# A change to a kernel

A Trainium2 kernel in raw Bass for eight cores. Each change is traced through the code before it is run; then its result is given, and at the end why.

## The inputs

From the reference program:

~~~python
kernel_name = 'mk_decoder_postln_d2_seqx_r8_bf7d46'
~~~

The reference program's inputs, by name, type and shape, before any split over the cores:

~~~text
x: float32 [32, 128, 128]
ctx_1024: float32 [32, 128, 128]
fside_BxSx4_0: float32 [32, 128, 4]
L0_attn_Wq: float32 [128, 128]
L0_attn_bq: float32 [128]
L0_attn_Wk: float32 [32, 128]
L0_attn_bk: float32 [32]
L0_attn_Wv: float32 [32, 128]
L0_attn_bv: float32 [32]
L0_attn_Wo: float32 [128, 128]
L0_attn_bo: float32 [128]
L0_xattn_Wq: float32 [128, 1024]
L0_xattn_Wk: float32 [128, 1024]
L0_xattn_Wv: float32 [128, 1024]
L0_xattn_Wo: float32 [1024, 128]
L0_ffn_switch_w: float32 [128, 8]
L0_ffn_switch_b: float32 [8]
L0_ffn_w1: float32 [8, 128, 512]
L0_ffn_b1: float32 [8, 512]
L0_ffn_w2: float32 [8, 512, 128]
L0_ffn_b2: float32 [8, 128]
L1_attn_w_qkv: float32 [3072, 128]
L1_attn_w_out: float32 [128, 1024]
L1_attn_b_out: float32 [128]
L1_xattn_Wq: float32 [1024, 128]
L1_xattn_bq: float32 [1024]
L1_xattn_Wk: float32 [1024, 128]
L1_xattn_bk: float32 [1024]
L1_xattn_Wv: float32 [1024, 128]
L1_xattn_bv: float32 [1024]
L1_xattn_Wo: float32 [128, 1024]
L1_xattn_bo: float32 [128]
L1_xattn_Wg: float32 [16, 8]
L1_xattn_bg: float32 [16]
L1_ffn_router_w: float32 [128, 8]
L1_ffn_router_b: float32 [8]
L1_ffn_w1: float32 [8, 128, 512]
L1_ffn_b1: float32 [8, 512]
L1_ffn_w2: float32 [8, 512, 128]
L1_ffn_b2: float32 [8, 128]
~~~

## The kernel

This version passes the check below. Parts that the changes do not touch are left out, as marked.

~~~python
from contextlib import ExitStack
import numpy as np
import concourse.bass as bass
from concourse import mybir
F32 = mybir.dt.float32
BF16 = mybir.dt.bfloat16
I32 = mybir.dt.int32
NO_SIGN = 0x7FFFFFFF
ALU = mybir.AluOpType
ACT = mybir.ActivationFunctionType
AX = mybir.AxisListType
NCORES = 8
NB = 32 // NCORES
S = 128
D = 128
H = 16
G = 4
HG = H // G
E = 8
F = 512
FC = F // 128
HB = 2
HALVES = NB // HB
TB = HB * S
EPS = 1e-5
CLIP = 1e-6
NEG = -1e30
TWO_PI_HI = 6.28125
TWO_PI_LO = 2 * np.pi - 6.28125
MAGIC = 1.5 * 2.0 ** 23
ANGLE_MAX = 3.1415925
PREPARE_AT, INVERT_AT = (4, 0), (4, 3)
DISTANCE_AT, FLOOR_AT, LOG_AT = ((5, 0), (6, 0)), ((5, 1), (6, 1)), (6, 3)
DIFFERENCE_AT = ((8, 1), (8, 2))
ANGLE_AT = (((8, 3), (9, 0), (9, 1)), ((9, 2), (9, 3), (10, 0)))
BOUND_AT, SINE_AT = ((10, 1), (10, 2)), (11, 3)
SCHEDULE = (
    (("rope", -1),),
    (("rope", 0),),
    (("rope", 1),),
    (("rope", 2),),
    (("rope", 3), ("cross0", -1)),
    (("rope", 4), ("cross0", 0), ("geometry", 4)),
    (("rope", 5), ("cross0", 1), ("geometry", 5)),
    (("rope", 6), ("cross0", 2), ("geometry", 6)),
    (("cross0", 3), ("experts0", -1)),
    (("experts0", 0), ("cross0", 4), ("geometry", 8)),
    (("cross0", 5), ("experts0", 1), ("levels", -2), ("geometry", 9)),
    (("experts0", 2), ("levels", -1), ("cross1", -3), ("geometry", 10)),
    (("experts0", 3), ("geometry", 11), ("levels", 0)),
    (("levels", 1), ("cross1", -2)),
    (("levels", 2),),
    (("levels", 3), ("cross1", -1)),
    (("cross1", 0), ("levels", 4)),
    (("cross1", 1),),
    (("cross1", 2),),
    (("cross1", 3), ("experts1", -1)),
    (("experts1", 0), ("cross1", 4)),
    (("cross1", 5), ("experts1", 1)),
    (("experts1", 2),),
    (("experts1", 3),),
)
class Core:
    def __init__(self, nc, stack, dram):
        self.nc, self.stack, self.dram = nc, stack, dram
        self.sems = {}
        self.freed = {}
        self.started = self.sem("constants_set")
        self.stored = self.sem("outputs_stored")
        self.bank = [stack.enter_context(nc.psum_tensor(f"bank{i}", [128, 512], F32)) for i in range(8)]
        self.x_all = self.sb("x_all", [128, NB * D])
        self.xT_all = self.sb("xT_all", [128, NB * S])
        self.cT_all = self.sb("cT_all", [128, NB * S])
        self.logits_all = self.sb("logits_all", [128, NB * E])
        self.ident = self.sb("ident", [128, 128])
        self.half_power = self.sb("half_power", [128, HB])
        self.eps_tile = self.sb("eps_tile", [128, HB])
        self.zeros = self.sb("zeros", [128, 1])
        self.quarter_turn = self.sb("quarter_turn", [128, 1])
        self.half = self.sb("half", [128, 1])
        self.dve_mark = self.sb("dve_mark", [128, 1])
        self.att_wo = self.sb("att_wo", [128, H * 64 // 128, D])
        self.att_w = [self.sb(f"att_w{n}", [128, H * 64]) for n in "qkv"]
        self.late_mem = self.sb("late_mem", [128, 4 * H * 64])
        self.late_w = [self.late_mem[:, i * H * 64:(i + 1) * H * 64] for i in range(3)]
        self.late_wo = self.late_mem[:, 3 * H * 64:4 * H * 64].rearrange("p (c n) -> p c n", n=D)
        self.qT_mem = self.sb("qT_mem", [128, 2, 8 * 192])
        self.kT_mem = self.sb("kT_mem", [128, 2, 8 * 224])
        self.val_mem = self.sb("val_mem", [128, 2, H * 68])
        self.probs_mem = self.sb("probs_mem", [128, G, HG * S])
        self.ctx_mem = self.sb("ctx_mem", [128, 2, H, 64])
        self.ctxT_mem = self.sb("ctxT_mem", [128, 8, S])
        self.s_x = self.sem("x_loaded")
        self.s_ctx = self.sem("context_loaded")
        self.att_loaded = self.sem("att_weights_loaded")
        self.lev_loaded = self.sem("lev_weights_loaded")
        self.late_loaded = self.sem("late_weights_loaded")
    def sb(self, name, shape, dt=F32, stack=None):
        return (stack or self.stack).enter_context(self.nc.sbuf_tensor(name, shape, dt))
    def sem(self, name):
        if name not in self.sems:
            self.sems[name] = self.nc.alloc_semaphore(name)
        return self.sems[name]
    def wait_apart(self, v, sem, value):
        v.wait_ge(sem, value)
        v.tensor_copy(self.dve_mark[:, :], self.eps_tile[:, 0:1])
    def take_banks(self, rank, **of):
        self.freed[rank] = {int(name[4:]): told for name, told in of.items()}
        return self.freed, rank
def claim(engine, before, *banks):
    freed, rank = before
    for bank in banks:
        users = [r for r in range(rank) if bank in freed.get(r, ())]
        if users:
            engine.wait_ge(*freed[users[-1]][bank])
def broadcast_rows(ap, n):
    return bass.AP(tensor=ap.tensor, offset=ap.offset, ap=[[0, n]] + [list(p) for p in ap.ap])
class Geometry:
    NJ = 8
    PB = NB // 2
    K = 64
    W = NJ * S
    ANGLE_STEPS = 5 * PB
    def __init__(self, core, emb):
        NJ, PB, W = self.NJ, self.PB, self.W
        self.core, self.dram, self.emb = core, core.dram, emb
        used = 0
        def part(n):
            nonlocal used
            used += n
            return core.late_mem[:, used - n:used]
        self.pos = part(PB * W)
        BOXES = 2 * PB * (S + NJ)
        self.boxes = part(BOXES)
        used -= BOXES
        self.lo, self.hi, self.lo_j, self.hi_j = part(PB * S), part(PB * S), part(PB * NJ), part(PB * NJ)
        self.size, self.size_j = part(PB * S), part(PB * NJ)
        self.quarter_turn = core.quarter_turn
        self.sines, self.cosines = self.pos, core.late_mem[:, PB * W:2 * PB * W]
        self.turns = self.cosines[:, (PB - 1) * W:PB * W]
        self.s_in = core.sem("geo_boxes_loaded")
        self.s_pre = core.sem("geo_prepared")
        self.s_inv = core.sem("geo_sizes_inverted")
        self.s_dist = core.sem("geo_distance_step")
        self.s_floor = core.sem("geo_floor_step")
        self.s_log = core.sem("geo_logs_ready")
        self.s_diff = core.sem("geo_difference_ready")
        self.s_ang = core.sem("geo_angle_step")
        self.s_abs = core.sem("geo_abs_ready")
        self.s_feat = core.sem("geo_features_ready")
        self.s_out = core.sem("geo_stored")
    def load(self, sp):
        sp.dma_start(self.boxes, self.dram["boxes_wide"]).then_inc(self.s_in, 16)
    def store(self, sp):
        for trig, t in enumerate((self.sines, self.cosines)):
            sp.wait_ge(self.s_feat, trig + 1)
            sp.dma_start(self.emb[:, trig, :, :].rearrange("q p w -> p q w"),
                         t.rearrange("p (q w) -> p q w", q=self.PB)).then_inc(self.s_out, 16)
    def pair(self, t, q):
        return t[:, q * self.W:(q + 1) * self.W]
    def by_pairs(self, t, q, r0, r1):
        return self.pair(t, q)[r0:r1].rearrange("p (n m) -> p n m", n=self.NJ)
    def grid(self, t, q, r0, r1):
        return t[r0:r1, q * S:(q + 1) * S].rearrange("p (a n) -> p a n", a=1).broadcast_to([r1 - r0, self.NJ, S])
    def columns(self, t, q, r0, r1):
        return t[r0:r1, q * self.NJ:(q + 1) * self.NJ].rearrange("p (n a) -> p n a", a=1)\
            .broadcast_to([r1 - r0, self.NJ, S])
    def gpsimd(self, pool):
        K = self.K
        def prepare():
            lo, hi, lo_j, hi_j = self.lo, self.hi, self.lo_j, self.hi_j
            pool.wait_ge(self.s_in, 16)
            pool.tensor_tensor(self.size, hi, lo, ALU.subtract)
            pool.tensor_tensor(self.size_j, hi_j, lo_j, ALU.subtract).then_inc(self.s_pre, 1)
            pool.wait_ge(self.s_pre, 1)
            pool.tensor_scalar(self.size, self.size, 1.0, 1.0, ALU.mult, ALU.add)
            pool.tensor_scalar(self.size_j, self.size_j, 1.0, 1.0, ALU.mult, ALU.add).then_inc(self.s_pre, 1)
            pool.tensor_tensor(lo[0:K], lo[0:K], hi[0:K], ALU.add)
            pool.tensor_tensor(lo_j[0:K], lo_j[0:K], hi_j[0:K], ALU.add).then_inc(self.s_pre, 1)
            pool.wait_ge(self.s_pre, 3)
            pool.tensor_scalar(lo[0:K], lo[0:K], 0.5, 0.0, ALU.mult, ALU.add)
            pool.tensor_scalar(lo_j[0:K], lo_j[0:K], 0.5, 0.0, ALU.mult, ALU.add).then_inc(self.s_pre, 1)
        def quarter(k, g):
            if (k, g) == PREPARE_AT:
                prepare()
        return quarter
    def vector(self, v):
        K, pos = self.K, self.pos
        def distance(q):
            t = self.by_pairs(pos, q, 0, K)
            v.wait_ge(self.s_pre, 4)
            v.tensor_tensor(t, self.grid(self.lo, q, 0, K), self.columns(self.lo_j, q, 0, K), ALU.subtract)\
                .then_inc(self.s_dist, 1)
            v.wait_ge(self.s_inv, 1)
            v.wait_ge(self.s_dist, 2 * q + 1)
            v.tensor_tensor(t, t, self.grid(self.size, q, 0, K), ALU.mult).then_inc(self.s_dist, 1)
        def floor(q):
            t = self.pair(pos, q)[0:K]
            v.wait_ge(self.s_dist, 2 * q + 2)
            v.tensor_scalar(t.bitcast(I32), t.bitcast(I32), NO_SIGN, None, ALU.bitwise_and).then_inc(self.s_floor, 1)
            v.wait_ge(self.s_floor, 2 * q + 1)
            v.tensor_scalar(t, t, 0.001, None, ALU.max).then_inc(self.s_floor, 1)
        def difference(q):
            v.wait_ge(self.s_log, 1)
            v.tensor_tensor(self.by_pairs(pos, q, K, 128), self.grid(self.lo, q, K, 128),
                            self.columns(self.lo_j, q, K, 128), ALU.subtract).then_inc(self.s_diff, 1)
        def angle(q, part):
            t, m, n = self.pair(pos, q), self.turns, 5 * q
            if part == 0:
                v.wait_ge(self.s_log, 2)
                v.wait_ge(self.s_diff, q + 1)
                v.tensor_scalar(t, t, 100.0, None, ALU.mult).then_inc(self.s_ang, 1)
                v.wait_ge(self.s_ang, n + 1)
                v.tensor_scalar(m, t, float(1 / (2 * np.pi)), MAGIC, ALU.mult, ALU.add).then_inc(self.s_ang, 1)
            elif part == 1:
                v.wait_ge(self.s_ang, n + 2)
                v.tensor_scalar(m, m, MAGIC, None, ALU.subtract).then_inc(self.s_ang, 1)
                v.wait_ge(self.s_ang, n + 3)
                v.scalar_tensor_tensor(out=t, in0=m, scalar=-TWO_PI_HI, in1=t, op0=ALU.mult, op1=ALU.add)\
                    .then_inc(self.s_ang, 1)
            else:
                v.wait_ge(self.s_ang, n + 4)
                v.scalar_tensor_tensor(out=t, in0=m, scalar=-TWO_PI_LO, in1=t, op0=ALU.mult, op1=ALU.add)\
                    .then_inc(self.s_ang, 1)
        def bound(q):
            t = self.pair(pos, q)
            v.wait_ge(self.s_ang, self.ANGLE_STEPS)
            v.tensor_scalar(t, t, ANGLE_MAX, -ANGLE_MAX, ALU.min, ALU.max).then_inc(self.s_abs, 1)
            v.wait_ge(self.s_abs, 2 * q + 1)
            v.tensor_scalar(self.pair(self.cosines, q).bitcast(I32), t.bitcast(I32), NO_SIGN, None, ALU.bitwise_and)\
                .then_inc(self.s_abs, 1)
        def quarter(k, g):
            if (k, g) == INVERT_AT:
                v.wait_ge(self.s_pre, 2)
                v.reciprocal(self.size[0:K], self.size[0:K]).then_inc(self.s_inv, 1)
            for q in range(self.PB):
                if (k, g) == DISTANCE_AT[q]:
                    distance(q)
# ... lines 239 to 247 left out
    def scalar(self, act):
        K = self.K
        def logs():
            act.wait_ge(self.s_pre, 2)
            act.activation(self.lo[K:128], self.size[K:128], ACT.Ln)
            act.activation(self.lo_j[K:128], self.size_j[K:128], ACT.Ln).then_inc(self.s_log, 1)
            act.wait_ge(self.s_floor, 2 * self.PB)
            act.activation(self.pos[0:K], self.pos[0:K], ACT.Ln).then_inc(self.s_log, 1)
        def quarter(k, g):
            if (k, g) == LOG_AT:
                logs()
            elif (k, g) == SINE_AT:
                act.preload_act_table(ACT.Sin)
                act.wait_ge(self.s_abs, 2 * self.PB)
                act.activation(self.sines, self.pos, ACT.Sin).then_inc(self.s_feat, 1)
                act.activation(self.cosines, self.cosines, ACT.Sin, bias=self.quarter_turn[:, :], scale=-1.0)\
                    .then_inc(self.s_feat, 1)
                act.preload_act_table(ACT.Exp)
        return quarter
class Tail:
    def __init__(self, core, st, name, bank, bias=None, router=None, x_ready=None, b0=0, done=0):
        self.core, self.bank, self.bias, self.router, self.x_ready = core, bank, bias, router, x_ready
        self.b0, self.done = b0, done
        self.steps = 3 + (bias is not None)
        sb = lambda n, shape: core.sb(f"{name}{b0}_{n}", shape, stack=st)
# ... lines 273 to 277 left out
        sem = lambda n: core.sem(f"{name}_{n}")
# ... lines 279 to 288 left out
    def before(self, b):
        return self.done + self.steps * (b - self.b0)
    def tokens(self, t, b):
        return t[:, (b % NB) * 128:(b % NB + 1) * 128]
# ... lines 293 to 307 left out
    def rsqrt(self, pool, b):
        pool.wait_ge(self.res_step, self.before(b + 1))
        pool.tensor_tensor(self.vpe[:, :], self.mv[:, 1:2], self.core.eps_tile[:, 0:1], ALU.add)\
            .then_inc(self.eps_added, 1)
        pool.wait_ge(self.eps_added, b + 1)
        pool.tensor_tensor(self.rstd[:, :], self.vpe[:, :], self.core.half_power[:, 0:1], ALU.pow)\
            .then_inc(self.rstd_ready, 1)
    def normalise(self, v, b):
        v.wait_ge(self.rstd_ready, b + 1)
        v.tensor_scalar(self.tokens(self.core.x_all, b), self.res[:, :], self.mv[:, 0:1], self.rstd[:, 0:1],
                        ALU.subtract, ALU.mult).then_inc(self.xn_ready, 1)
    def turn_x(self, pe, b, bank):
        pe.wait_ge(self.xn_ready, b + 1)
        pe.transpose(bank, self.tokens(self.core.x_all, b), self.core.ident[:, :]).then_inc(self.x_turned, 1)
    def move_xT(self, act, b, bank):
        act.wait_ge(self.x_turned, b + 1)
        act.activation(self.tokens(self.core.xT_all, b), bank, ACT.Copy).then_inc(self.x_moved, 1)
    def route(self, pe, b):
        pe.wait_ge(self.x_moved, b + 1)
        pe.matmul(self.bank[:, S:S + E], self.tokens(self.core.xT_all, b), self.router[0], start=True, stop=True)\
            .then_inc(self.logits_ready, 1)
    def move_logits(self, v, b):
        v.wait_ge(self.logits_ready, b + 1)
        lb = b % NB
        v.tensor_tensor(self.core.logits_all[:, lb * E:(lb + 1) * E], self.bank[:, S:S + E], self.router[1],
                        ALU.add).then_inc(self.logits_moved, 1)
    def bank_free(self, pe, b):
        pe.wait_ge(self.x_moved, b + 1)
        pe.wait_ge(self.logits_moved, b + 1)
class Phase:
    def __init__(self, tensor=None, scalar=None, vector=None, gpsimd=None):
        self.tensor, self.scalar, self.vector, self.gpsimd = tensor, scalar, vector, gpsimd
def rope_phase(core, st, scratch):
    dram = core.dram
    HD, VW = 8, 32
    sb = lambda n, shape: core.sb(f"rope_{n}", shape, stack=st)
    sem = lambda n: core.sem(f"rope_{n}")
# ... lines 345 to 387 left out
    X_LOADS = 2
    tail = Tail(core, st, "rope", bank_t, bias[:, :], None, lambda b: (core.s_x, 16 * X_LOADS))
    core.take_banks(0, bank0=(s_shift, G * NB), bank1=(s_shift, G * NB), bank2=(s_pT, G * NB), bank3=(s_raw, NB),
                    bank4=(s_mov[0], 2 * NB), bank5=(s_mov[1], NB), bank6=(s_cTm, NB), bank7=(tail.x_moved, NB))
    FIRST_LOADS = 3
    def load(sp):
        sp.dma_start(core.xT_all[:, :], dram["xT"]).then_inc(s_w, 16)
        sp.dma_start(first[:, :], dram["a0_first"]).then_inc(s_w, 16)
        sp.dma_start(core.ident[:, :], dram["identity"]).then_inc(s_w, 16)
    def load_rest(sp):
        sp.dma_start(core.x_all[:, :], dram["x"]).then_inc(core.s_x, 16)
        sp.dma_start(out_w[:, :], dram["a0_out"]).then_inc(core.s_x, 16)
# ... lines 400 to 442 left out
        def turn_back(b):
            pe.wait_ge(s_raw, b + 1)
            if b > 0:
                pe.wait_ge(s_cTm, b)
            for i in range(HG):
                mm = pe.transpose(bank_b[:, i * S:(i + 1) * S], raw[:, i, :], core.ident[:, :])
            mm.then_inc(s_back, 1)
        def turn_context(b):
            pe.wait_ge(s_norm, b + 1)
            pe.transpose(bank_b[:, 0:S], ctx[:, b % 2, :, :].rearrange("p h d -> p (h d)"),
                         core.ident[:, :]).then_inc(s_cT, 1)
        def project_out(b):
            pe.wait_ge(s_cTm, b + 1)
            if b > 0:
                pe.wait_ge(tail.x_moved, b)
            pe.matmul(bank_t[:, 0:D], ctxT[:, :], wo[:, :], start=True, stop=True).then_inc(tail.out_ready, 1)
        def turn_x(b):
            pe.wait_ge(tail.res_step, tail.before(b) + 1)
            tail.turn_x(pe, b, bank_t[:, 0:S])
        def warm(n):
            zero = kT[:, 1, :, :].rearrange("p g n -> p (g n)").bitcast(BF16)
            for _ in range(n):
                pe.matmul(bank_o[:, :], zero[:, 0:128], zero[:, 0:512], start=True, stop=True)
# ... lines 466 to 505 left out
            def wide(t, a, e):
                return t[:, a:e].rearrange("p (a d) -> p a d", a=1).broadcast_to([128, 20, e - a])
# ... lines 508 to 511 left out
            def by_group(t3):
                return t3.rearrange("p (g i) d -> p g i d", g=G)
# ... lines 514 to 516 left out
        def empty(b, part):
            if part == 0:
                rotate(b)
            if part == 2:
                v.wait_ge(s_prj[1], b + 1)
                v.tensor_copy(val[:, b % 2, :, 0:HD], z[:, 160:192].rearrange("p (h d) -> p h d", d=HD))\
                    .then_inc(s_val, 1)
# ... lines 524 to 578 left out
        def move_probs(b, i):
            act.wait_ge(s_turn, HG * b + i + 1)
            if b > 0:
                act.wait_ge(s_ctx, b)
            act.activation(probsT[:, :, i, :], bank_p[:, :].rearrange("p (g n) -> p g n", g=G), ACT.Copy)\
                .then_inc(s_pT, 1)
# ... lines 585 to 592 left out
        def move_context(b):
            act.wait_ge(s_cT, b + 1)
            act.activation(ctxT[:, :], bank_b[:, 0:S], ACT.Copy).then_inc(s_cTm, 1)
        def move_raw(b):
            act.wait_ge(s_ctx, b + 1)
            if b > 0:
                act.wait_ge(s_back, b)
            act.activation(raw[:, :, :].rearrange("p i n -> p (i n)"), bank_o[:, :], ACT.Copy).then_inc(s_raw, 1)
# ... lines 601 to 623 left out
    def gpsimd(pool):
        def quarter(k, g):
            if g == 2 and 2 <= k < NB + 2:
                tail.rsqrt(pool, k - 2)
        return quarter
# ... lines 629 to 631 left out
def cross_phase(core, st, layer, x_before, xT_before, router, emb=None, scratch=None):
# ... lines 633 to 636 left out
    HD, CH, FILLS = 64, 8, 3
    SCALE = float(HD) ** -0.5
    sb = lambda n, shape, dt=F32: core.sb(f"cross{layer}_{n}", shape, dt, stack=st)
    sem = lambda n: core.sem(f"cross_{n}")
# ... lines 641 to 672 left out
    if boxes:
        KB = 96
# ... lines 675 to 697 left out
    before = core.take_banks(
        1 + 3 * layer, bank0=(s_exp, G * BEND), bank1=(s_exp, G * BEND), bank2=(s_pT, G * BEND),
        bank4=(s_mov[1 if boxes else 0], FILLS * BEND), bank6=(tail.logits_moved, BEND),
        **(dict(bank7=(s_cTm, 2 * BEND), bank5=(s_gated, G * NB), bank3=(s_gated, G * NB)) if boxes
           else dict(bank3=(s_cTm, 2 * BEND), bank5=(s_mov[1], FILLS * BEND))))
    def bank_j(b, k):
        return core.bank[5 if k == 1 and (not boxes or b == B0) else 4]
    def head(g, i):
        return 8 * (g // 2) + 2 * i + g % 2
    def load(sp):
        for t, source in wl:
            sp.dma_start(t, source).then_inc(s_w, 16)
    def load_weights(sp):
        for t, n in zip((wq, wk, wv), "qkv"):
            sp.dma_start(t, dram[f"{w}_w{n}"]).then_inc(w_loaded[0], 16)
        sp.dma_start(wo, dram[w + "_wo"].rearrange("(c p) n -> p c n", p=128)).then_inc(w_loaded[0], 16)
    def load_feats(sp, b):
        par = b % 2
        if b >= 2:
            sp.wait_ge(s_box, 2 * (b - 1))
        for trig in range(2):
            for kind in range(2):
                p, r = 64 * trig + 32 * kind, 64 * kind + 32 * par
                sp.dma_start(feats[p:p + 32, par, :, :].rearrange("p a n -> p (a n)"),
                             emb[b // 2, trig, r:r + 32, :]).then_inc(s_feats[par], 16)
    def tensor(pe):
        def fill(k, b, n):
            if boxes and b > B0 and k == 1:
                pe.wait_ge(s_mov[0], FILLS * b + n + 1)
            elif boxes and b > B0 and (b, n) != (B0 + 1, 0):
                pe.wait_ge(s_mov[1], FILLS * b + n)
            elif b > 0 or n > 0:
                pe.wait_ge(s_mov[k], FILLS * b + n)
# ... lines 731 to 810 left out
        def turn_x(b):
            pe.wait_ge(tail.res_step, tail.before(b) + 1)
            tail.turn_x(pe, b, bank_t[:, 0:S])
        def fold_value_bias():
            pe.wait_ge(s_bias, 1)
            for c in range(CH):
                mm = pe.matmul(bank_t[:, 3 * D:4 * D], bv_wide[:, c, :], wo[:, c, :], start=(c == 0),
                               stop=(c == CH - 1))
            mm.then_inc(s_bias, 1)
# ... lines 820 to 892 left out
        def largest(b, g):
            t = G * b + g
            v.wait_ge(s_scores, t + 1)
            if t >= 2:
                v.wait_ge(s_exp, t - 1)
            v.tensor_reduce(top[:, g % 2, :], bank_s[g % 2][:, :].rearrange("p (h n) -> p h n", h=HG), AX.X, ALU.max,
                            negate=True).then_inc(s_top, 1)
# ... lines 900 to 910 left out
        def move_context(b, half):
            v.wait_ge(s_ctx, 2 * b + half + 1)
            if half == 0 and b > B0:
                v.wait_ge(tail.out_ready, b)
            v.tensor_copy(ctxT[:, 4 * half:4 * half + 4, :].rearrange("p c n -> p (c n)"), bank_o[:, :])\
                .then_inc(s_cTm, 1)
# ... lines 917 to 955 left out
            def normalise_previous():
                if now and g > 0:
                    normalise_probs(b, g - 1)
                elif last and g == 0:
                    normalise_probs(b - 1, 3)
# ... lines 961 to 1007 left out
            h0 = head(g, 0)
            act.activation(probsT[:, h0:h0 + 7:2, :], bank_p[:, :].rearrange("p (h n) -> p h n", h=HG), ACT.Copy)\
                .then_inc(s_pT, 1)
        def exponentials(b, g):
            t = G * b + g
            act.wait_ge(s_top, t + 1)
            if t >= G:
                act.wait_ge(s_turn, t - 3)
            for i in range(HG):
                at, minus_top = bank_s[g % 2][:, i * S:(i + 1) * S], top[:, g % 2, i:i + 1]
                if boxes:
                    ins = act.activation(probs[:, g, i, :], at, ACT.Exp, bias=minus_top)
                else:
                    ins = act.activation(probs[:, g, i, :], at, ACT.Exp, bias=minus_top,
                                         accum_out=sums[:, g, i:i + 1])
            ins.then_inc(s_exp, 1)
        def move_context(b, half):
            act.wait_ge(s_ctx, 2 * b + half + 1)
            if half == 0 and b > B0:
                act.wait_ge(tail.out_ready, b)
            act.activation(ctxT[:, 4 * half:4 * half + 4, :].rearrange("p c n -> p (c n)"), bank_o[:, :],
                           ACT.Copy).then_inc(s_cTm, 1)
        def quarter(k, g):
            b = B0 + k
            now, last, older = 0 <= k < NB, 0 <= k - 1 < NB, k >= 2
            if k <= -2:
                return
            if k == -1:
                if g == 0:
                    act.wait_ge(s_w, 16 * len(wl))
                    if boxes:
                        act.wait_ge(s_bq, 1)
                empty(B0, g)
                if boxes:
                    empty(B0, g, 1)
                return
            if g == 2 and older:
                tail.move_xT(act, b - 2, bank_t[:, 0:S])
            if now and boxes:
                exponentials(b, g)
            if g >= 2 and now:
                move_probs(b, g - 2)
            elif g < 2 and last:
                move_probs(b - 1, g + 2)
            if now and not boxes:
                exponentials(b, g)
            if k + 1 < NB:
                empty(b + 1, g)
            if last and boxes and g % 2 == 0:
                move_context(b - 1, g // 2)
        return quarter
    def gpsimd(pool):
        def quarter(k, g):
            if g == 0 and k >= 2:
                tail.rsqrt(pool, B0 + k - 2)
        return quarter
    phase = Phase(tensor, scalar, vector, gpsimd)
    phase.load, phase.load_weights, phase.load_feats, phase.tail = load, load_weights, load_feats, tail
    phase.projected = [(s, FILLS * BEND) for s in s_prj]
    return phase
class Experts:
    GATE_STEPS, GATE_EXP = (9, 18), (2, 8)
    def __init__(self, core):
        self.core = core
        sb, sem = core.sb, lambda n: core.sem("experts_" + n)
        self.w1 = sb("experts_w1", [128, 2, E, F])
        self.w2 = sb("experts_w2", [128, E, FC, D])
        self.b1 = sb("experts_b1", [128, 2, E, FC])
        self.b2 = sb("experts_b2", [128, E * D])
        self.order = sb("experts_order", [128, E])
        self.hid = sb("experts_hidden", [128, 2, FC, TB])
        self.acc = sb("experts_acc", [128, 2, HB, D])
        self.gates = sb("experts_gates", [128, 2, HB, E])
        self.t_a = sb("experts_t_a", [128, HB, E])
        self.t_b = sb("experts_t_b", [128, HB, E])
        self.t_c = sb("experts_t_c", [128, HB, E])
        self.m_a = sb("experts_m_a", [128, HB])
        self.m_b = sb("experts_m_b", [128, HB])
        self.m_c = sb("experts_m_c", [128, HB])
        self.m_d = sb("experts_m_d", [128, HB])
        self.m_e = sb("experts_m_e", [128, HB])
        self.stats = sb("experts_stats", [128, HB, 6])
        self.mv = sb("experts_mv", [128, HB, 2])
        self.vpe = sb("experts_vpe", [128, HB])
        self.rstd = sb("experts_rstd", [128, HB])
        self.s_small = sem("biases_loaded")
        self.s_w1 = sem("w1_loaded")
        self.s_w2 = sem("w2_loaded")
        self.s_gate = sem("gate_step")
        self.s_gexp = sem("gate_exp")
        self.s_b2 = sem("second_biases_loaded")
        self.s_h = sem("hidden_ready")
        self.s_a = sem("activated")
        self.s_y = sem("y_ready")
        self.s_bias = sem("bias_added")
        self.s_acc = sem("accumulated")
        self.s_norm = sem("norm_step")
        self.s_eps = sem("eps_added")
        self.s_rs = sem("rstd_ready")
        self.s_xn = sem("xn_ready")
    def load_small(self, sp):
        for layer in range(2):
            sp.dma_start(self.b1[:, layer, :, :].rearrange("p e c -> p (e c)"), self.core.dram[f"f{layer}_b1"])\
                .then_inc(self.s_small, 16)
        sp.dma_start(self.order[:, :], broadcast_rows(self.core.dram["order"], 128)).then_inc(self.s_small, 16)
    def load_b2(self, sp, layer):
        if layer > 0:
            sp.wait_ge(self.s_xn, HALVES * layer)
        sp.dma_start(self.b2[:, :], broadcast_rows(self.core.dram[f"f{layer}_b2"].rearrange("e d -> (e d)"), 128))\
            .then_inc(self.s_b2, 16)
    def load_w1(self, sp, layer, pair):
        sp.dma_start(self.w1[:, layer, 2 * pair:2 * pair + 2, :],
                     self.core.dram[f"f{layer}_w1"][2 * pair:2 * pair + 2].rearrange("e p f -> p e f"))\
            .then_inc(self.s_w1, 16)
    def load_w2(self, sp, layer):
        if layer > 0:
            sp.wait_ge(self.s_y, E * HALVES * layer)
        for e in range(E):
            sp.dma_start(self.w2[:, e, :, :],
                         self.core.dram[f"f{layer}_w2"][e].rearrange("(c p) n -> p c n", p=128))\
                .then_inc(self.s_w2, 16)
    def layer(self, layer, tail, tail_batches):
        core = self.core
        top2 = layer == 1
        func = ACT.Relu if top2 else ACT.Gelu_apprx_tanh
        bank_h, at_y = core.bank[0:2], (3, 5) if top2 else (7,)
        STEPS = E * HALVES
        before = core.take_banks(2 + 3 * layer, bank0=(self.s_a, FC * STEPS * (layer + 1)),
                                 bank1=(self.s_acc, STEPS) if layer == 0 else (self.s_a, FC * STEPS * 2),
                                 **{f"bank{n}": (self.s_acc, STEPS * (layer + 1)) for n in at_y})
        def step_of(k, g):
            tile, e = HALVES * layer + k // 2, 4 * (k % 2) + g
            return tile, e, E * tile + e
        def tokens(t, tile):
            c0 = (tile % HALVES) * TB
            return t[:, c0:c0 + TB]
        def gate_steps(tile):
            return sum(HALVES * n for n in self.GATE_STEPS[:layer]) + (tile % HALVES) * self.GATE_STEPS[layer]
        def hidden_chunk(c):
            return bank_h[c // 2][:, (c % 2) * TB:(c % 2 + 1) * TB]
        def y_half(i):
            if i == STEPS - 1:
                return bank_h[1][:, 0:TB]
            return core.bank[at_y[i % len(at_y)]][:, (i % 2) * TB:(i % 2 + 1) * TB]
        def tensor(pe):
            def hidden(tile, e, i):
                if e == 0:
                    pe.wait_ge(tail.x_moved, tail_batches + HB * (tile % HALVES + 1))
                for half in range(2):
                    if i > 0:
                        pe.wait_ge(self.s_a, FC * (i - 1) + 2 * half + 2)
                    for c in (2 * half, 2 * half + 1):
                        mm = pe.matmul(hidden_chunk(c), self.w1[:, layer, e, c * 128:(c + 1) * 128],
                                       tokens(core.xT_all, tile), start=True, stop=True)
                    mm.then_inc(self.s_h, 1)
            def values(i):
                e = i % E
                pe.wait_ge(self.s_a, FC * (i + 1))
                if i >= len(at_y) and i != STEPS - 1:
                    pe.wait_ge(self.s_acc, i + 1 - len(at_y))
                for t in range(HB):
                    for c in range(FC):
                        mm = pe.matmul(y_half(i)[:, t * D:(t + 1) * D], self.hid[:, i % 2, c, t * S:(t + 1) * S],
                                       self.w2[:, e, c, :], start=(c == 0), stop=(c == FC - 1))
                mm.then_inc(self.s_y, 1)
            def quarter(k, g):
                tile, e, i = step_of(k, g)
                first, last = i % STEPS == 0, i % STEPS == STEPS - 1
                if k == -1:
                    return
                if first:
                    pe.wait_ge(self.s_small, 16 * 3)
                    pe.wait_ge(self.s_w1, 16 * E // 2 * (layer + 1))
                    pe.wait_ge(self.s_w2, 16 * E * (layer + 1))
                    claim(pe, before, 0, 1)
                hidden(tile, e, i)
                if first:
                    claim(pe, before, *at_y)
                else:
                    values(i - 1)
                if last:
                    values(i)
            return quarter
        def scalar(act):
            def exponentials(tile):
                act.wait_ge(self.s_gate, gate_steps(tile) + self.GATE_EXP[layer])
                if top2:
                    act.activation(self.m_e[:, :], self.m_d[:, :], ACT.Exp).then_inc(self.s_gexp, 1)
                else:
                    act.activation(self.t_b[:, :, :], self.t_c[:, :, :], ACT.Exp).then_inc(self.s_gexp, 1)
            def quarter(k, g):
                tile, e, i = step_of(k, g)
                if k == -1:
                    if g == 3:
                        act.wait_ge(self.s_small, 16 * 3)
                        exponentials(tile + 1)
                        if not top2:
                            act.preload_act_table(func)
                    return
                if e == 0 and i % STEPS > 0:
                    exponentials(tile)
                    if not top2:
                        act.preload_act_table(func)
                for c in range(FC):
                    act.wait_ge(self.s_h, 2 * i + c // 2 + 1)
                    act.activation(self.hid[:, i % 2, c, :], hidden_chunk(c), func,
                                   bias=self.b1[:, layer, e, c:c + 1]).then_inc(self.s_a, 1)
                if e == E - 1 and i % STEPS < STEPS - 1 and not top2:
                    act.preload_act_table(ACT.Exp)
            return quarter
        def vector(v):
            def choose(tile, part):
                n = gate_steps(tile)
                if part == 1:
                    n += 8 if top2 else 6
                lb = HB * (tile % HALVES)
                t_a, t_b, t_c = self.t_a, self.t_b, self.t_c
                m_a, m_b, m_c, m_d, m_e = self.m_a, self.m_b, self.m_c, self.m_d, self.m_e
                gates = self.gates[:, tile % 2, :, :]
                lg = core.logits_all[:, lb * E:(lb + HB) * E].rearrange("p (b e) -> p b e", e=E)
                rank = self.order[:, :].rearrange("p (a e) -> p a e", a=1).broadcast_to([128, HB, E])
                def step(ins):
                    nonlocal n
                    n += 1
                    ins.then_inc(self.s_gate, 1)
                def did(ins):
                    step(ins)
                    v.wait_ge(self.s_gate, n)
                def wide(t):
                    return t[:, :].rearrange("p (b a) -> p b a", a=1).broadcast_to([128, HB, E])
                def first_of_largest(source, top, pick):
                    did(v.tensor_tensor(pick, source, wide(top), ALU.is_equal))
                    did(v.tensor_tensor(t_a[:, :, :], pick, rank, ALU.mult))
                    did(v.tensor_reduce(m_b[:, :], t_a[:, :, :], AX.X, ALU.max))
                    did(v.tensor_tensor(pick, t_a[:, :, :], wide(m_b), ALU.is_equal))
                if part == 0:
                    v.wait_ge(tail.logits_moved, tail_batches + HB * (tile % HALVES + 1))
                    did(v.tensor_reduce(m_a[:, :], lg, AX.X, ALU.max))
                    if not top2:
                        step(v.tensor_tensor(t_c[:, :, :], lg, wide(m_a), ALU.subtract))
                    first_of_largest(lg, m_a, gates)
                    if top2:
                        did(v.scalar_tensor_tensor(out=t_b[:, :, :], in0=gates, scalar=NEG, in1=lg, op0=ALU.mult,
                                                   op1=ALU.add))
                        did(v.tensor_reduce(m_c[:, :], t_b[:, :, :], AX.X, ALU.max))
                        step(v.tensor_tensor(m_d[:, :], m_c[:, :], m_a[:, :], ALU.subtract))
                elif not top2:
                    v.wait_ge(self.s_gexp, tile + 1)
                    did(v.tensor_reduce(m_c[:, :], t_b[:, :, :], AX.X, ALU.add))
                    did(v.reciprocal(m_c[:, :], m_c[:, :]))
                    did(v.tensor_tensor(gates, gates, wide(m_c), ALU.mult))
                else:
                    first_of_largest(t_b[:, :, :], m_c, t_c[:, :, :])
                    v.wait_ge(self.s_gexp, tile + 1)
                    did(v.tensor_scalar(m_a[:, :], m_e[:, :], 1.0, None, ALU.add))
                    did(v.reciprocal(m_a[:, :], m_a[:, :]))
                    step(v.tensor_tensor(gates, gates, wide(m_a), ALU.mult))
                    did(v.tensor_tensor(m_b[:, :], m_e[:, :], m_a[:, :], ALU.mult))
                    did(v.tensor_tensor(t_c[:, :, :], t_c[:, :, :], wide(m_b), ALU.mult))
# ... lines 1267 to 1344 left out
def levels_phase(core, st, x_before):
    dram = core.dram
    HD, CH = 64, 8
    PAIRS, COARSE = 48, 64
    WIDE = COARSE + S
    VW = HD + 4
    FILLS = 3
    sb = lambda n, shape, dt=F32: core.sb(f"levels_{n}", shape, dt, stack=st)
    sem = lambda n: core.sem(f"levels_{n}")
# ... lines 1354 to 1400 left out
    SETS = 7
    COARSE_STEPS = 5
    before = core.take_banks(3, bank0=(s_norm, G * NB), bank1=(s_norm, G * NB), bank2=(s_shift, 2 * NB),
                             bank3=(s_shift, 2 * NB), bank4=(s_mov[0], FILLS * NB), bank5=(s_mov[1], FILLS * NB),
                             bank6=(tail.x_moved, NB), bank7=(tail.res_step, tail.before(NB)))
    def heads(g):
        return [8 * (g % 2) + 2 * i + g // 2 for i in range(HG)]
    def load(sp):
        for t, source in wl:
            sp.dma_start(t, source).then_inc(s_w, 16)
    def load_weights(sp, projected, projected_out):
        for read in projected:
            sp.wait_ge(*read)
        for t, n in zip(core.att_w, "qkv"):
            sp.dma_start(t[:, :], dram[f"a1_w{n}"]).then_inc(core.lev_loaded, 16)
        sp.wait_ge(*projected_out)
        sp.dma_start(wo[:, :, :], dram["a1_wo"].rearrange("(c p) n -> p c n", p=128)).then_inc(core.lev_loaded, 16)
    def bank_to_store(copy, par, f):
        bank = bank_j[f % 2]
        h0 = 4 * (f % 2)
        if f < 4:
            return copy((qT, kT)[f // 2][:, par, h0:h0 + 4, COARSE:WIDE], bank[:, :].rearrange("p (c n) -> p c n", c=4))
        return copy(val[:, par, 2 * h0:2 * h0 + 8, 0:HD], bank[:, :].rearrange("p (h d) -> p h d", d=HD))
    def tensor(pe):
        def turn_in(b):
            pe.wait_ge(*x_before(b))
            if b > 0:
                pe.wait_ge(s_xe, b)
            pe.transpose(bank_x[:, (b % 2) * S:(b % 2 + 1) * S], core.x_all[:, b * D:(b + 1) * D],
                         core.ident[:, :]).then_inc(s_in, 1)
        def turn_x(b):
            if b == 0:
                pe.wait_ge(s_xe, NB)
            else:
                pe.wait_ge(tail.x_moved, b)
            tail.turn_x(pe, b, bank_x[:, 2 * S:3 * S])
        def pair_and_four(t, a, z):
            return t[:, a:2 * z - a].rearrange("p (a n) -> p a n", a=2)[:, :, 0:16]
# ... lines 1439 to 1479 left out
        def weigh_values(b, g):
            X = g // 2
# ... lines 1482 to 1503 left out
        def project_out(b):
            pe.wait_ge(s_cTm, 2 * (b + 1))
            for c in range(CH):
                mm = pe.matmul(bank_t[:, 0:D], ctxT[:, c, :], wo[:, c, :], start=(c == 0), stop=(c == CH - 1))
            mm.then_inc(tail.out_ready, 1)
# ... lines 1509 to 1596 left out
        def move_in(b):
            act.wait_ge(s_in, b + 1)
            act.activation(xT_in[:, b % 2, :], bank_x[:, (b % 2) * S:(b % 2 + 1) * S], ACT.Copy).then_inc(s_xe, 1)
        def exponentials(b, X):
            act.wait_ge(s_shift, 2 * b + X + 1)
            act.activation(probs[:, X, :, :].rearrange("p h n -> p (h n)"),
                           shifted[:, X, :, :].rearrange("p h n -> p (h n)"), ACT.Exp,
                           scale=float(HD) ** -0.5).then_inc(s_exp, 1)
        def empty(b, *fills):
            if b >= NB:
                return
            for f in fills:
                act.wait_ge(s_prj[f % 2], FILLS * b + f // 2 + 1)
                bank_to_store(lambda o, i: act.activation(o, i, ACT.Copy), b % 2, f).then_inc(s_mov[f % 2], 1)
        def move_context(b, half):
            act.wait_ge(s_cT, 2 * b + half + 1)
            act.activation(ctxT[:, 4 * half:4 * half + 4, :].rearrange("p c n -> p (c n)"), bank_t[:, :], ACT.Copy)\
                .then_inc(s_cTm, 1)
# ... lines 1615 to 1769 left out
            n = COARSE_STEPS * b + 3 * k
            for j in range(2):
                pool.wait_ge(s_mov[j], FILLS * b + k + 1)
            x = t[:, :, COARSE + t0:COARSE + t0 + 2 * PAIRS]
            pool.tensor_tensor(t[:, :, 0:PAIRS], x[:, :, 0:2 * PAIRS:2], x[:, :, 1:2 * PAIRS:2], ALU.add)\
                .then_inc(s_pool, 1)
            pool.wait_ge(s_pool, n + 1)
            pool.tensor_tensor(t[:, :, PAIRS:COARSE], t[:, :, p0:p0 + 32:2], t[:, :, p0 + 1:p0 + 32:2], ALU.add)\
                .then_inc(s_pool, 1)
            if k == 0:
                pool.wait_ge(s_pool, n + 2)
                pool.tensor_copy(t[:, :, 16:32], t[:, :, PAIRS:COARSE]).then_inc(s_pool, 1)
        def place(b, X):
            pool.wait_ge(s_fineT, 2 * b + X + 1)
            pool.tensor_tensor(probsT[0:32, X, :, 33:64:2], fineT[0:32, X, :, 0:16],
                               core.zeros[0:32, :].rearrange("p (a n) -> p a n", a=1).broadcast_to([32, 8, 16]),
                               ALU.add)
            pool.tensor_copy(probsT[0:64, X, :, 67:128:4], fineT[0:64, X, :, 16:32]).then_inc(s_placed, 1)
        def quarter(k, g):
            if k == -2:
                if g == 0:
                    pool.wait_ge(s_w, 16 * len(wl))
                    pool.memset(probsT[:, :, :, :], 0.0).then_inc(s_set, 1)
                    pool.memset(fine[:, :, :, :], 0.0).then_inc(s_set, 1)
                return
            if k == -1:
                if g == 2:
                    coarse(0, 0)
                elif g == 3:
                    coarse(0, 1)
                return
            if k == NB:
                if g == 1:
                    tail.rsqrt(pool, k - 1)
                return
            if g == 1:
                if k + 1 < NB:
                    coarse(k + 1, 0)
                place(k, 0)
                if k > 0:
                    place(k, 1)
            elif g == 2:
                if k + 1 < NB:
                    coarse(k + 1, 1)
                if k == 0:
                    place(k, 1)
                if k >= 1:
                    tail.rsqrt(pool, k - 1)
        return quarter
    phase = Phase(tensor, scalar, vector, gpsimd)
    phase.s_xe = s_xe
    phase.load, phase.load_weights, phase.tail = load, load_weights, tail
    return phase
def decoder_kernel(nc, dram, out, emb):
    with ExitStack() as stack:
        core = Core(nc, stack, dram)
        experts = Experts(core)
        cross0 = cross_phase(core, stack, 0, lambda b: (rope.tail.xn_ready, b + 1),
                             lambda b: (rope.tail.x_moved, b + 1), "f0_router")
        with ExitStack() as st:
            rope = rope_phase(core, st, experts.hid[:, :, :, :].rearrange("p a c n -> p (a c n)"))
        experts0 = experts.layer(0, cross0.tail, 0)
        levels = levels_phase(core, stack, lambda b: (experts.s_xn, b // HB + 1))
        geometry = Geometry(core, emb)
        cross1 = cross_phase(core, stack, 1, lambda b: (levels.tail.xn_ready, b - NB + 1),
                             lambda b: (levels.tail.x_moved, b - NB + 1), "f1_router", emb,
                             experts.hid[:, 0, :, :].rearrange("p c n -> p (c n)"))
        experts1 = experts.layer(1, cross1.tail, NB)
        phases = dict(rope=rope, cross0=cross0, experts0=experts0, levels=levels, cross1=cross1, experts1=experts1,
                      geometry=Phase(scalar=geometry.scalar, vector=geometry.vector, gpsimd=geometry.gpsimd))
        with nc.Block() as block:
            @block.sync
            def _(sp):
                rope.load(sp)
                rope.load_rest(sp)
                sp.dma_start(core.cT_all[:, :], dram["ctxT"]).then_inc(core.s_ctx, 16)
                experts.load_w1(sp, 0, 0)
                experts.load_w1(sp, 0, 1)
                cross0.load(sp)
                cross0.load_weights(sp)
                experts.load_small(sp)
                geometry.load(sp)
                experts.load_b2(sp, 0)
                experts.load_w2(sp, 0)
                experts.load_w1(sp, 0, 2)
                experts.load_w1(sp, 0, 3)
                sp.wait_ge(rope.tail.x_moved, NB)
                levels.load(sp)
                cross1.load(sp)
                levels.load_weights(sp, cross0.projected, (cross0.tail.out_ready, NB))
                experts.load_w1(sp, 1, 0)
                experts.load_w1(sp, 1, 1)
                geometry.store(sp)
                sp.wait_ge(geometry.s_out, 32)
                cross1.load_weights(sp)
                cross1.load_feats(sp, 0)
                cross1.load_feats(sp, 1)
                experts.load_b2(sp, 1)
                experts.load_w1(sp, 1, 2)
                cross1.load_feats(sp, 2)
                experts.load_w2(sp, 1)
                experts.load_w1(sp, 1, 3)
                cross1.load_feats(sp, 3)
                for h in range(HALVES):
                    sp.wait_ge(experts.s_xn, HALVES + h + 1)
                    sp.dma_start(out[h * HB:(h + 1) * HB, :, :].rearrange("b p n -> p b n"),
                                 core.x_all[:, h * TB:(h + 1) * TB].rearrange("p (b n) -> p b n", b=HB))\
                        .then_inc(core.stored, 16)
                sp.wait_ge(core.stored, 16 * HALVES)
            @block.tensor
            def _(pe):
                run(phases, lambda p: p.tensor, pe)
            @block.scalar
            def _(act):
                run(phases, lambda p: p.scalar, act)
            @block.vector
            def _(v):
                run(phases, lambda p: p.vector, v)
            @block.gpsimd
            def _(pool):
                pool.memset(core.half_power[:, :], -0.5)
                pool.memset(core.zeros[:, :], 0.0)
                pool.memset(core.half[:, :], 0.5)
                pool.memset(core.quarter_turn[:, :], float(np.pi / 2))
                pool.memset(core.eps_tile[:, :], EPS).then_inc(core.started, 1)
                pool.wait_ge(core.started, 1)
                run(phases, lambda p: p.gpsimd, pool)
def run(phases, program, engine):
    quarters = {name: program(p)(engine) for name, p in phases.items() if program(p)}
    for slots in SCHEDULE:
        for g in range(4):
            for name, k in slots:
                if name in quarters:
                    quarters[name](k, g)
def constants():
    f = np.float32
    c = {"identity": np.eye(128, dtype=f)}
    inv_freq = (f(1.0) / f(10000.0) ** (np.arange(0, 8, 2, dtype=f) / f(8))).astype(f)
    ang = (np.arange(S, dtype=f)[:, None] * inv_freq[None, :]).astype(f)
    cos, sin = np.cos(ang).astype(f), np.sin(ang).astype(f)
    c["rope_cos"] = np.concatenate([cos, cos], 1)
    c["rope_sin"] = np.concatenate([-sin, sin], 1)
    c["order"] = np.arange(E, 0, -1).astype(f)
    r = np.arange(32)
    near = (r[:, None] // 16 == r[None, :] // 16) & (r[None, :] <= r[:, None])
    far = r[:, None] // 16 == r[None, :] // 16
    m = np.where(np.concatenate([near, far], 1), 0.0, NEG).astype(f)
    c["level_mask"] = np.tile(m, (4, 1))
    q = np.arange(128) // 32
    c["quadrant"] = (q[:, None] == np.arange(4)[None, :]).astype(f)
    lw = np.array([[1, 0, 0, 0], [.5, 1, 0, 0], [.25, .25, 1, 0], [.25, .25, .5, 1]], dtype=f)
    c["level_weight"] = lw[q]
    c["level_scale"] = np.where(np.arange(128) % 32 < 16, 1 / 4, 1 / 16).astype(f)[:, None]
    return c
def host_arrays(x, ctx_1024, fside_BxSx4_0, **w):
    a = {k: np.asarray(v) for k, v in w.items()}
    x, ctx, box = np.asarray(x), np.asarray(ctx_1024), np.asarray(fside_BxSx4_0)
    cst = constants()
    def rows(t):
        return np.repeat(t[None, :], 128, 0)
    c = {"x": x.transpose(1, 0, 2).reshape(S, -1), "xT": x.transpose(2, 0, 1).reshape(D, -1),
         "ctxT": ctx.transpose(2, 0, 1).reshape(D, -1)}
    boxT = box.transpose(0, 2, 1)
    wide, few = [], []
    for side in range(2):
        t = boxT[:, 2 * side:2 * side + 2, :].reshape(NB // 2, 2, 2, S)
        wide.append(np.repeat(t.transpose(1, 2, 0, 3).reshape(4, NB // 2 * S), 16, 0))
        few.append(t.reshape(NB // 2, 2, 2, 8, 16).transpose(1, 2, 4, 0, 3).reshape(64, NB // 2 * 8))
    corners = np.concatenate(wide + few, 1)
    c["boxes_wide"] = np.concatenate([corners, corners], 0)
    c["a0_first"] = np.concatenate(
        [a["L0_attn_Wq"].T, a["L0_attn_Wk"].T, a["L0_attn_Wv"].T,
         rows(np.concatenate([a["L0_attn_bq"], a["L0_attn_bk"], a["L0_attn_bv"]])),
         cst["rope_cos"], cst["rope_sin"]], 1)
    c["a0_out"] = np.concatenate([a["L0_attn_Wo"].T, rows(a["L0_attn_bo"])], 1)
    for k in ("q", "k", "v", "o"):
        c["x0_w" + k] = a["L0_xattn_W" + k]
        c["x1_w" + k] = a["L1_xattn_W" + k].T
    qkv = a["L1_attn_w_qkv"]
    for i, k in enumerate("qkv"):
        c["a1_w" + k] = qkv[i * 1024:(i + 1) * 1024].T
    c["a1_wo"] = a["L1_attn_w_out"].T
    c["a1_bo"] = a["L1_attn_b_out"]
    for k in ("q", "k", "v"):
        c["x1_b" + k] = a["L1_xattn_b" + k].reshape(8, 128).T
    c["x1_bo"] = a["L1_xattn_bo"]
    c["x1_bg"] = a["L1_xattn_bg"]
    wg = a["L1_xattn_Wg"]
# ... lines 1958 to 1968 left out
BATCHED = ("x", "ctx_1024", "fside_BxSx4_0")
def kernel(**inputs):
# ... lines 1971 to 1974 left out
    for core in range(NCORES):
        mine = {k: np.asarray(v)[core * NB:(core + 1) * NB] if k in BATCHED else v for k, v in inputs.items()}
        per_core.append({"in_" + k: v for k, v in host_arrays(**mine).items()})
    dram = {k[3:]: nc.dram_tensor(k, v.shape, mybir.dt.from_np(v.dtype), kind="ExternalInput").ap()
            for k, v in per_core[0].items()}
    out = nc.dram_tensor("out_x", (NB, S, D), F32, kind="ExternalOutput").ap()
    emb = nc.dram_tensor("box_features", (NB // 2, 2, 128, 8 * S), F32, kind="Internal").ap()
# ... lines 1982 to 1985 left out
~~~

## The check

Each version is built for the chip and then run in the instruction-level simulator with its race detector on. The run must end, and the outputs must be finite and agree with the reference within bounds. A version can fail by a data race, a semaphore race, a deadlock, NaN or inf, wrong values, a read of memory that it has not written, or a refusal by the build. The simulator fills memory that was never written with NaN and refuses most reads of bytes that still belong to an earlier tile.

## Change 1, to the kernel above

~~~diff
--- before.py
+++ after.py
@@ -82,6 +82,7 @@
         self.att_wo = self.sb("att_wo", [128, H * 64 // 128, D])
         self.att_w = [self.sb(f"att_w{n}", [128, H * 64]) for n in "qkv"]
         self.late_mem = self.sb("late_mem", [128, 4 * H * 64])
+        self.geo_mem = self.sb("geo_mem", [128, 4 * H * 64])
         self.late_w = [self.late_mem[:, i * H * 64:(i + 1) * H * 64] for i in range(3)]
         self.late_wo = self.late_mem[:, 3 * H * 64:4 * H * 64].rearrange("p (c n) -> p c n", n=D)
         self.qT_mem = self.sb("qT_mem", [128, 2, 8 * 192])
@@ -128,7 +129,7 @@
         def part(n):
             nonlocal used
             used += n
-            return core.late_mem[:, used - n:used]
+            return core.geo_mem[:, used - n:used]
         self.pos = part(PB * W)
         BOXES = 2 * PB * (S + NJ)
         self.boxes = part(BOXES)
@@ -136,7 +137,7 @@
         self.lo, self.hi, self.lo_j, self.hi_j = part(PB * S), part(PB * S), part(PB * NJ), part(PB * NJ)
         self.size, self.size_j = part(PB * S), part(PB * NJ)
         self.quarter_turn = core.quarter_turn
-        self.sines, self.cosines = self.pos, core.late_mem[:, PB * W:2 * PB * W]
+        self.sines, self.cosines = self.pos, core.geo_mem[:, PB * W:2 * PB * W]
         self.turns = self.cosines[:, (PB - 1) * W:PB * W]
         self.s_in = core.sem("geo_boxes_loaded")
         self.s_pre = core.sem("geo_prepared")
@@ -1091,7 +1092,7 @@
         self.vpe = sb("experts_vpe", [128, HB])
         self.rstd = sb("experts_rstd", [128, HB])
         self.s_small = sem("biases_loaded")
-        self.s_w1 = sem("w1_loaded")
+        self.s_w1 = [sem("w1_loaded0"), sem("w1_loaded1")]
         self.s_w2 = sem("w2_loaded")
         self.s_gate = sem("gate_step")
         self.s_gexp = sem("gate_exp")
@@ -1118,7 +1119,7 @@
     def load_w1(self, sp, layer, pair):
         sp.dma_start(self.w1[:, layer, 2 * pair:2 * pair + 2, :],
                      self.core.dram[f"f{layer}_w1"][2 * pair:2 * pair + 2].rearrange("e p f -> p e f"))\
-            .then_inc(self.s_w1, 16)
+            .then_inc(self.s_w1[layer], 16)
     def load_w2(self, sp, layer):
         if layer > 0:
             sp.wait_ge(self.s_y, E * HALVES * layer)
@@ -1177,7 +1178,7 @@
                     return
                 if first:
                     pe.wait_ge(self.s_small, 16 * 3)
-                    pe.wait_ge(self.s_w1, 16 * E // 2 * (layer + 1))
+                    pe.wait_ge(self.s_w1[layer], 16 * E // 2)
                     pe.wait_ge(self.s_w2, 16 * E * (layer + 1))
                     claim(pe, before, 0, 1)
                 hidden(tile, e, i)
@@ -1853,22 +1854,20 @@
                 experts.load_w2(sp, 0)
                 experts.load_w1(sp, 0, 2)
                 experts.load_w1(sp, 0, 3)
+                cross1.load_weights(sp)
+                for pair in range(E // 2):
+                    experts.load_w1(sp, 1, pair)
                 sp.wait_ge(rope.tail.x_moved, NB)
                 levels.load(sp)
                 cross1.load(sp)
                 levels.load_weights(sp, cross0.projected, (cross0.tail.out_ready, NB))
-                experts.load_w1(sp, 1, 0)
-                experts.load_w1(sp, 1, 1)
                 geometry.store(sp)
                 sp.wait_ge(geometry.s_out, 32)
-                cross1.load_weights(sp)
                 cross1.load_feats(sp, 0)
                 cross1.load_feats(sp, 1)
                 experts.load_b2(sp, 1)
-                experts.load_w1(sp, 1, 2)
                 cross1.load_feats(sp, 2)
                 experts.load_w2(sp, 1)
-                experts.load_w1(sp, 1, 3)
                 cross1.load_feats(sp, 3)
                 for h in range(HALVES):
                     sp.wait_ge(experts.s_xn, HALVES + h + 1)
~~~

### Trace

1. The hunks, in order.
- `Core.__init__`: adds `geo_mem`, `[128, 4096]` F32.
- `Geometry.__init__`: `part` and `self.cosines` now slice `geo_mem` instead of `late_mem`.
- `Experts.__init__`: `s_w1` becomes two semaphores, `w1_loaded0` and `w1_loaded1`.
- `load_w1`: increments `self.s_w1[layer]`.
- Expert `tensor` quarter: waits `self.s_w1[layer]` for `16 * E // 2`.
- Sync queue: `cross1.load_weights` and the four layer-1 `load_w1` calls move in front of `sp.wait_ge(rope.tail.x_moved, NB)`. Their former places are removed.

2. Geometry layout in the new tensor. NJ = 8, PB = 2, W = 1024.
- `pos` is 0..2048.
- `boxes` is 2 * 2 * 136 = 544 columns, 2048..2592. `used` is wound back and `lo`, `hi`, `lo_j`, `hi_j` take 256 + 256 + 16 + 16 = 544, the same range.
- `size` and `size_j` take 256 + 16, ending at 2864.
- `cosines` is 2048..4096 and `turns` is its second 1024, 3072..4096.

The last column used is 4096, the tensor's width. Every access is in bounds, and `turns` still starts above `size_j`.

3. Could geometry read a byte of `geo_mem` that nothing wrote, now that weights no longer pass through that memory?
- The box DMA writes 2048..2592 on 128 partitions, and `prepare` waits `s_in` 16 before reading.
- `size` is written by Pool before `s_pre` 2, which the reciprocal and the `Ln` wait for.
- `pos[0:64]` is written by `distance(0)` and `distance(1)`, and rows 64..127 by `difference`.
- `angle` part 0 multiplies all 128 rows only after `s_log` 2 and `s_diff` q+1.
- `turns` is written by the MAGIC `tensor_scalar` and read after `s_ang` n+2.
- `cosines` halves 0 and 1 are written by `bound(0)` and `bound(1)`, and the final `Sin` waits `s_abs` 4.

Each read has a producer inside geometry under the new name. The dispatch of some quarters is left out (lines 239 to 247), but it is not edited.

4. Can `cross1.load_weights` overwrite something live? Its operands `wq, wk, wv, wo` are bound in left-out lines. `late_w` and `late_wo` are the printed 4096-column split with a matching name, and `late_loaded` is the matching semaphore. `levels.load_weights` writes `core.att_w` after `cross0.projected`, so cross0 holds the `att_w` set. The old order needed `sp.wait_ge(geometry.s_out, 32)` because geometry lived in `late_mem`.

With geometry out, no printed code reads or writes `late_mem` apart from these weights. Rope's printed scratch is `experts.hid`. Rope's own allocations are left out, so a view of `late_mem` there cannot be excluded. No printed line shows one.

5. Does the reverse hold: does anything overwrite the cross1 weights after the early load? The four transfers go to 0..1024, 1024..2048, 2048..3072 and 3072..4096 of `late_mem`, each written once. Geometry's `pos`, `boxes` and `turns` are now in the other tensor. The weights stay until cross1 reads them behind its load semaphore, whose wait is in left-out code. The count is still four DMAs, 64 in all, and is not altered by when they are issued.

6. Layer-1 `w1`: `self.w1[:, layer, 2 * pair:2 * pair + 2, :]` has a layer index, so pairs 0..3 of layer 1 write the second half of `w1`. Layer-0 matmuls read `self.w1[:, 0, e, ...]`. The regions are disjoint.

Is `w1` lent to anyone as scratch? The calls hand out only `experts.hid`, to rope and cross1, and the phases receive `core`, not `experts`. Nothing printed reads the layer-1 half before experts1. The unguarded early load therefore has no other user to collide with.

7. Semaphore counts for `w1`. With one shared semaphore, early layer-1 completions could have filled the layer-0 count: the Trainium skill's DMA page says increments of several DMAs in flight mix on one semaphore, so a threshold can pass early. Here layer 0 has four DMAs on `w1_loaded0`, final value 64, waited for at 16 * 8 // 2 = 64. Layer 1 has four on `w1_loaded1`, final 64, waited for at 64. Both waits are for the full total, so no other increment can meet them.

Another user of the old scalar `s_w1` would fail on a list. The printed users are `load_w1` and the `first` branch, both edited. Lines 1267 to 1344 are left out and are not guessed at.

8. Are any waits lost on the sync queue? No `wait_ge` is deleted. The moved DMAs stood behind `x_moved`, the cross0 waits and `s_out`, and steps 4 to 6 found no printed data dependence on those.

`cross1.load_feats(sp, 0)` still follows `sp.wait_ge(geometry.s_out, 32)`. The two stores add 16 + 16 = 32, so `emb` has landed in DRAM before it is read. `load_w2(sp, 1)` still waits `s_y` 16, and `load_b2(sp, 1)` still waits `s_xn` 2. Both protect single-copy buffers that were not changed.

9. Deadlock. The moved calls contain no wait, so SP reaches `x_moved` NB as before. Rope's inputs are issued at the head of the queue and cross0's before the moved block. `geometry.store` needs `s_feat`, which depends on the box load issued earlier. Freeing `late_mem` adds no edge. PE waits `w1_loaded1` at 64, and all four increments come from DMAs issued before any SP wait. No cycle appears.

10. Operand legality of the moved and renamed accesses. Pool touches only SBUF slices of `geo_mem`, and the ACT `Ln`/`Sin` and DVE operands keep their partition ranges. Column offsets are multiples of 4 bytes. `difference` reads and writes rows 64..127 for all operands, and `distance` rows 0..63. The quadrants match as before. The semaphore count rises by one, while the full number is partly in left-out code.

11. Space. `geo_mem` costs 4096 * 4 = 16384 bytes per partition.
- Printed `Core` tensors: x, xT and cT 6144, logits and ident 640, small tiles 32, att weights 16384, `late_mem` 16384, `geo_mem` 16384, qT 12288, kT 14336, val 8704, probs 8192, ctx 8192, ctxT 4096. Sum 111776.
- Experts: w1 32768, w2 16384, b1 256, b2 4096, order 32, hid 8192, acc 2048, gates and temporaries 440. Sum 64216.

Together 175992 of the about 208 KiB of usable bytes that the Trainium skill's SBUF page leaves after the descriptor scratch. About 37000 remain for the rope, cross0, levels and cross1 tiles. Their allocations are mostly left out: `feats` probably takes 8192 and the levels `probsT` about 8192. Rope's stack closes before levels allocates. The total cannot be formed, so this stays an unresolved risk and not a finding.

12. Weighing. No printed line yields a fault. The riskiest new access is the early `cross1.load_weights` write into `late_mem`, closed by `return core.geo_mem[:, used - n:used]` and the `geo_mem` slice in `self.cosines`. The early `w1` load is closed by `.then_inc(self.s_w1[layer], 16)` and its matching wait. A refusal for lack of SBUF space is the main doubt, with a hidden user of `late_mem` behind it. The forecast is that the version passes.

Verdict before the run: it passes the check (chance of passing: 77 in 100).

### Result

The version passed the check. It also gave the right result on a Trainium2 chip.

## Why change 1 passed

A near version failed with a semaphore race:

~~~text
SemaphoreRace: PE (I-834) waits for semaphore $108 experts_w1_loaded >= 64, which can be met by SP (I-79) (incremented it to 48), SP (I-80) (incremented it to 64) and also by SP (I-87) (incremented it to 112), SP (I-88) (incremented it to 128): on hardware the wait may pass after either.
~~~

From that version to this one:

~~~diff
--- before.py
+++ after.py
@@ -1093,5 +1093,5 @@
         self.rstd = sb("experts_rstd", [128, HB])
         self.s_small = sem("biases_loaded")
-        self.s_w1 = sem("w1_loaded")
+        self.s_w1 = [sem("w1_loaded0"), sem("w1_loaded1")]
         self.s_w2 = sem("w2_loaded")
         self.s_gate = sem("gate_step")
@@ -1120,5 +1120,5 @@
         sp.dma_start(self.w1[:, layer, 2 * pair:2 * pair + 2, :],
                      self.core.dram[f"f{layer}_w1"][2 * pair:2 * pair + 2].rearrange("e p f -> p e f"))\
-            .then_inc(self.s_w1, 16)
+            .then_inc(self.s_w1[layer], 16)
     def load_w2(self, sp, layer):
         if layer > 0:
@@ -1179,5 +1179,5 @@
                 if first:
                     pe.wait_ge(self.s_small, 16 * 3)
-                    pe.wait_ge(self.s_w1, 16 * E // 2 * (layer + 1))
+                    pe.wait_ge(self.s_w1[layer], 16 * E // 2)
                     pe.wait_ge(self.s_w2, 16 * E * (layer + 1))
                     claim(pe, before, 0, 1)
~~~

The easiest place to break was the count on the layer-1 `w1` loads, now issued before any wait on SP. The version keeps `.then_inc(self.s_w1[layer], 16)` with `pe.wait_ge(self.s_w1[layer], 16 * E // 2)`: each semaphore gets four DMAs, 64 in all, and the wait asks for all 64.

The near version has one `experts_w1_loaded`. Its message says the wait for 64 can be met by I-79 and I-80 (48, 64) or by I-87 and I-88 (112, 128). These are likely layer 0 pairs 2 and 3 and layer 1 pairs 2 and 3. The DMA skill page gives the same rule: DMAs in flight on one semaphore can fill each other's count.

In the starting kernel the layer-1 loads stood behind `sp.wait_ge(*projected_out)`, cross0's `out_ready` at NB. PE likely gives that increment after its own wait for 64, since SCHEDULE puts `("experts0", 0)` before `("cross0", 4)`; `project_out` is left out.

The moved data is safe as well: `return core.geo_mem[:, used - n:used]` and the `geo_mem` slice in `self.cosines` take geometry out of `late_mem`, and layer 1 fills its own half of `self.w1`.

The trace in hindsight. Step 7 decided it, with steps 4 and 6 for the bytes. Step 8 is false in "The moved DMAs stood behind `x_moved`, the cross0 waits and `s_out`": layer-1 pairs 0 and 1 stood ahead of `geometry.store(sp)`, pair 2 stood also behind `load_b2`'s `s_xn` 2, and pair 3 also behind `load_w2`'s `s_y` 16. None of these guarded the bytes of `w1`, and the two semaphores take over what the cross0 wait did for the count, so the verdict is unharmed.

The byte sums in step 11 recount to 111776, 64216 and 175992. Steps 3, 4, 5, 7, 10 and 11 leaned on left-out lines; the sizes of `feats` and `probsT` were guesses. The pass settles the doubts over space and over a hidden user of `late_mem` or `s_w1`.

To carry over. When DMA loads for a later use move ahead of the waits that held them back, check whether they share a semaphore with earlier loads whose wait may still be pending, as well as whether their destination is free.
